# A change to a kernel

A Trainium2 kernel in Tile for eight cores. Each change is traced through the code before it is run; then its result is given, and at the end why.

## The inputs

From the reference program:

~~~python
kernel_name = 'mk_prb_d1_jaxref_r8_40f6f4'
~~~

The reference program's inputs, by name, type and shape, before any split over the cores:

~~~text
L0_attn_x: bfloat16 [2, 1024, 256]
L0_attn_Wq: bfloat16 [256, 256]
L0_attn_Wk: bfloat16 [64, 256]
L0_attn_Wv: bfloat16 [64, 256]
L0_attn_Wo: bfloat16 [256, 256]
L0_ffn_router_w: bfloat16 [256, 8]
L0_ffn_shared_gate: bfloat16 [256, 256]
L0_ffn_shared_up: bfloat16 [256, 256]
L0_ffn_shared_down: bfloat16 [256, 256]
L0_ffn_w_gate: bfloat16 [8, 256, 128]
L0_ffn_w_up: bfloat16 [8, 256, 128]
L0_ffn_w_down: bfloat16 [8, 128, 256]
~~~

## The kernel

This version passes the check below.

~~~python
import math
from contextlib import ExitStack
import numpy as np
import concourse.bass as bass
from concourse import mybir
BF = mybir.dt.bfloat16
F32 = mybir.dt.float32
I32 = mybir.dt.int32
ACT = mybir.ActivationFunctionType
ALU = mybir.AluOpType
AX = mybir.AxisListType
SCALE = 1.0 / math.sqrt(8.0)
EPS = 1e-5
LN_C = math.log(3.2 / math.sqrt(8.0))
NB = 2
SB = 3
MB = 1
FW = 264
def input_shard_spec():
    return {"L0_attn_x": ("core_a", None, None)}
def rope_table():
    inv = 1.0 / 10000.0 ** (np.arange(0, 8, 2, dtype=np.float32) / 8)
    fr = np.outer(np.arange(1024, dtype=np.float32), inv).astype(np.float32)
    emb = np.concatenate([fr, fr], -1).astype(np.float64)
    sin = np.sin(emb)
    sin[:, 0:4] *= -1.0
    t = np.concatenate([np.cos(emb), sin], -1).astype(np.float32)
    t = t.reshape(8, 128, 16).transpose(1, 0, 2)
    return np.ascontiguousarray(np.concatenate([t, t], 1).reshape(128, 256))
def kernel(tc, ins, outs):
    nc = tc.nc
    out = outs[0]
    x = ins["L0_attn_x"]
    tab = nc.inline_tensor(rope_table(), name="rope_tab")
    pid = nc.sync.partition_id()
    quarter = pid % 4
    with (
        tc.sbuf_pool(name="cst", bufs=1) as cp,
        tc.sbuf_pool(name="wrk", bufs=2) as wp,
        tc.psum_pool(name="psc", bufs=SB) as psc,
        tc.psum_pool(name="pacc", bufs=1) as pacc,
        tc.psum_pool(name="pm", bufs=MB) as pm,
        ExitStack() as stack,
    ):
        order = stack.enter_context(tc.manual_schedule(engines={mybir.EngineType.PE, mybir.EngineType.Activation}))
        nc.scalar.preload_act_table_set("natural_log_exp_and_others")
        xk = cp.tile([128, 8, 256], BF, name="xk")
        cs = cp.tile([128, 8, 16], F32, name="cs")
        def load_x(i):
            off = ((quarter + i) % 4) * 256 if i else quarter * 256
            nc.sync.dma_start(out=xk[:, 2 * i : 2 * i + 2, :], in_=x[0, bass.ds(off, 256), :].rearrange("(t p) f -> p t f", p=128))
        wkv = cp.tile([128, 256], BF, name="wkv")
        wq = cp.tile([128, 2, 256], BF, name="wq")
        nc.scalar.dma_start(out=wkv[0:64, :], in_=ins["L0_attn_Wk"][:, :])
        load_x(0)
        nc.scalar.dma_start(out=wq[:], in_=ins["L0_attn_Wq"].rearrange("(c p) f -> p c f", p=128))
        nc.sync.dma_start(out=cs[:].rearrange("p t f -> p (t f)"), in_=tab[:, bass.ds(quarter * 32, 128)])
        nc.scalar.dma_start(out=wkv[64:128, :], in_=ins["L0_attn_Wv"][:, :])
        for i in range(1, 4):
            load_x(i)
        wz = cp.tile([128, 512], BF, name="wz")
        nc.vector.memset(wz[:], 0.0)
        ones = cp.tile([128, 128], BF, name="ones")
        nc.vector.memset(ones[:], 1.0)
        idb = cp.tile([128, 128], BF, name="idb")
        nc.gpsimd.memset(idb[:], 0.0)
        nc.gpsimd.affine_select(
            out=idb[:], in_=idb[:], compare_op=ALU.not_equal, fill=1.0, base=0, pattern=[[-1, 128]], channel_multiplier=1
        )
        epst = cp.tile([128, 1], F32, name="epst")
        nc.vector.memset(epst[:], EPS)
        tiny = cp.tile([128, 1], F32, name="tiny")
        nc.vector.memset(tiny[:], 1e-12)
        Kp = cp.tile([128, 8, 2, 4, 32], BF, name="Kp")
        Qp = cp.tile([128, 2, 4, 2, 4, 32], BF, name="Qp")
        Va = cp.tile([128, 8, 8, 32], BF, name="Va")
        nc.vector.memset(Kp[:].rearrange("p a b c d -> p (a b c d)"), 0.0)
        nc.vector.memset(Kp[:, :, :, :, 8:9].rearrange("p a b c d -> p (a b c) d"), -1.0)
        nc.vector.memset(Qp[:, 0].rearrange("p b c d e -> p (b c d e)"), 0.0)
        def warm(n, cols=512):
            w = pacc.tile([128, 512], F32, name="warm", tag="acc")
            for _ in range(n):
                nc.tensor.matmul(w[:, 0:cols], lhsT=wz[:, 0:128], rhs=wz[:, 0:cols], start=True, stop=True)
        WT = cp.tile([128, 2, 384], BF, name="WT")
        ws = cp.tile([128, 384], F32, name="ws")
        wj = cp.tile([64, 256], F32, name="wj")
        wsq = cp.tile([64, 1], F32, name="wsq")
        bm = cp.tile([64, 8], F32, name="bm")
        bmw = cp.tile([64, 8], BF, name="bmw")
        kss = cp.tile([128, 8], F32, name="kss")
        stats = cp.tile([128, 8, 6], F32, name="stats")
        mv = cp.tile([128, 8, 2], F32, name="mv")
        lnv = cp.tile([128, 8, 1], F32, name="lnv")
        rstd = cp.tile([128, 8, 1], F32, name="rstd")
        negm = cp.tile([128, 8, 1], F32, name="negm")
        csr = cp.tile([128, 8, 16], F32, name="csr")
        def ln_stats(i):
            nc.vector.bn_stats(stats[:, i, :], xk[:, i])
            nc.vector.bn_aggr(mv[:, i, :], stats[:, i, :])
        def ln_finish(a, b):
            nc.scalar.activation(lnv[:, a:b, :], mv[:, a:b, 1:2], ACT.Ln, bias=epst[:])
            nc.scalar.activation(rstd[:, a:b, :], lnv[:, a:b, :], ACT.Exp, scale=-0.5)
            nc.vector.tensor_scalar(negm[:, a:b, :], mv[:, a:b, 0:1], -1.0, None, ALU.mult)
            nc.vector.tensor_tensor(csr[:, a:b, :], cs[:, a:b, :], rstd[:, a:b, :].broadcast_to([128, b - a, 16]), ALU.mult)
        xT = cp.tile([128, 8, 2, 128], BF, name="xT")
        def x_transpose(i0, n, eng):
            pt = psc.tile([128, n, 2, 128], BF, name="pt", tag="sc")
            for k in range(n):
                for ic in range(2):
                    nc.tensor.transpose(pt[:, k, ic, :], xk[:, i0 + k, ic * 128 : ic * 128 + 128], idb[:])
            o = xT[:, i0 : i0 + n].rearrange("p a b c -> p (a b c)")
            i = pt[:].rearrange("p a b c -> p (a b c)")
            if eng == "s":
                nc.scalar.copy(o, i)
            else:
                nc.vector.tensor_copy(o, i)
        def rope(eng, dst, src, c, n, tmp):
            shape = list(src.shape)
            cc = c[:, :, 0:8].unsqueeze(2).broadcast_to(shape)
            lo = c[:, :, 8:12].unsqueeze(2).broadcast_to(shape[:3] + [4])
            hi = c[:, :, 12:16].unsqueeze(2).broadcast_to(shape[:3] + [4])
            eng.tensor_tensor(tmp[0], src, cc, ALU.mult)
            eng.tensor_tensor(tmp[1][:, :, :, 0:4], src[:, :, :, 4:8], lo, ALU.mult)
            eng.tensor_tensor(tmp[1][:, :, :, 4:8], src[:, :, :, 0:4], hi, ALU.mult)
            eng.tensor_tensor(dst, tmp[0], tmp[1], ALU.add)
        KT = cp.tile([128, 8, 2, 128], BF, name="KT")
        own = {}
        def own_project(t, parts):
            po = psc.tile([128, NB, 512], F32, name="po", tag="sc")
            kq = cp.tile([128, 384], F32, name=f"kq{t}")
            own[t] = kq
            for ic in range(2):
                nc.tensor.matmul(po[:, 0, 0:384], lhsT=xT[:, t, ic, :], rhs=WT[:, ic, :], start=ic == 0, stop=ic == 1)
            return [
                lambda c0=c0, c1=c1: nc.vector.scalar_tensor_tensor(
                    kq[:, c0:c1], ws[:, c0:c1], negm[:, t, :], po[:, 0, c0:c1], ALU.mult, ALU.add
                )
                for c0, c1 in parts
            ]
        def k_rope(eng, k0, n, src):
            tk = wp.tile([128, 2, n, 8, 8], F32, name=f"tk{n}")
            rope(
                eng, Kp[:, k0 : k0 + n].rearrange("p k h g s -> p k (h g) s")[:, :, :, 0:8], src, csr[:, k0 : k0 + n, :], n, [tk[:, 0], tk[:, 1]]
            )
        def k_trans(k0, n, eng):
            pt = pm.tile([128, n, 2, 128], BF, name="ptk", tag="m")
            for k in range(n):
                for h in range(2):
                    nc.tensor.transpose(pt[:, k, h, :], Kp[:, k0 + k, h].rearrange("p g s -> p (g s)"), idb[:])
            o, i = KT[:, k0 : k0 + n].rearrange("p k h t -> p (k h t)"), pt[:].rearrange("p k h t -> p (k h t)")
            if eng == "v":
                nc.vector.tensor_copy(o, i)
            else:
                nc.scalar.copy(o, i)
        def v_scale(eng, k, src):
            eng.tensor_scalar(Va[:, k, :, 0:8], src.rearrange("p (h d) -> p h d", d=8), rstd[:, k, :], None, ALU.mult)
        def k_pair(k0):
            pk = pm.tile([128, 2, 128], F32, name="pk", tag="m")
            kc = wp.tile([128, 2, 128], F32, name="kc")
            for k in range(2):
                for ic in range(2):
                    nc.tensor.matmul(pk[:, k, :], lhsT=xT[:, k0 + k, ic, :], rhs=WT[:, ic, 0:128], start=ic == 0, stop=ic == 1)
            for k in range(2):
                nc.vector.scalar_tensor_tensor(kc[:, k, :], ws[:, 0:128], negm[:, k0 + k, :], pk[:, k, :], ALU.mult, ALU.add)
            k_rope(nc.vector, k0, 2, kc[:, :, 0:64].rearrange("p k (g d) -> p k g d", d=8))
            for k in range(2):
                v_scale(nc.gpsimd, k0 + k, kc[:, k, 64:128])
        QT = [[cp.tile([128, 4, 128], BF, name=f"QT{t}{h}") for h in range(2)] for t in range(2)]
        sbias = cp.tile([128, 2, 1], F32, name="sbias")
        def q_part(t, h0, nh):
            n = nh * 4
            src = own[t][:, 128 + h0 * 128 : 128 + (h0 + nh) * 128]
            qd = Qp[:, t, :, h0 : h0 + nh].rearrange("p r h g s -> p (h g) r s")
            sq = wp.tile([128, n * 4, 8], F32, name=f"sq{n}")
            s3 = src.rearrange("p (h d) -> p h d", d=8)
            nc.vector.tensor_tensor(sq[:], s3, s3, ALU.mult)
            q2 = wp.tile([128, n * 4], F32, name=f"q2{n}")
            nc.vector.tensor_reduce(q2[:], sq[:], AX.X, ALU.add)
            pr = wp.tile([128, n, 4], F32, name=f"pr{n}")
            nc.vector.tensor_tensor(
                pr[:], q2[:].rearrange("p (j r) -> p j r", r=4), kss[:, h0 * 4 : h0 * 4 + n].unsqueeze(2).broadcast_to([128, n, 4]), ALU.mult
            )
            lnp = wp.tile([128, n, 4], F32, name=f"lnp{n}")
            nc.scalar.activation(lnp[:], pr[:], ACT.Ln, bias=tiny[:])
            nc.scalar.activation(qd[:, :, :, 8], lnp[:], ACT.Exp, bias=sbias[:, t, :], scale=0.5)
            tq = wp.tile([128, 2, n, 4, 8], F32, name=f"tq{n}")
            c = csr[:, t : t + 1, :].broadcast_to([128, n, 16])
            rope(nc.vector, qd[:, :, :, 0:8], src.rearrange("p (j r d) -> p j r d", r=4, d=8), c, n, [tq[:, 0], tq[:, 1]])
        def q_trans(t, h, eng):
            pt = pm.tile([128, 4, 128], BF, name="ptq", tag="m")
            for r in range(4):
                nc.tensor.transpose(pt[:, r, :], Qp[:, t, r, h].rearrange("p g s -> p (g s)"), idb[:])
            if eng == "v":
                nc.vector.tensor_copy(QT[t][h][:], pt[:])
            else:
                nc.vector.tensor_copy(QT[t][h][:, 0:2], pt[:, 0:2])
                nc.scalar.copy(QT[t][h][:, 2:4], pt[:, 2:4])
        warm(9)
        nc.scalar.activation(wj[:], wkv[0:64, :], ACT.Square, accum_out=wsq[:])
        nc.vector.tensor_reduce(bm[:], idb[0:64, 0:64].rearrange("p (g d) -> p g d", d=8), AX.X, ALU.add)
        nc.vector.tensor_scalar(bmw[:], bm[:], wsq[:], None, ALU.mult)
        ln_stats(0)
        x_transpose(0, 1, "s")
        pw = psc.tile([128, 2, 384], BF, name="pw", tag="sc")
        def wq_transpose(oc):
            for ic in range(2):
                nc.tensor.transpose(pw[:, ic, 128 + oc * 128 : 256 + oc * 128], wq[:, oc, ic * 128 : ic * 128 + 128], idb[:])
        wq_transpose(0)
        for ic in range(2):
            nc.tensor.transpose(pw[:, ic, 0:128], wkv[:, ic * 128 : ic * 128 + 128], idb[:])
        nc.vector.tensor_copy(WT[:, :, 0:256], pw[:, :, 0:256])
        wq_transpose(1)
        nc.scalar.copy(WT[:, :, 256:384], pw[:, :, 256:384])
        ln_finish(0, 1)
        nc.vector.tensor_scalar(sbias[:, 0, :], lnv[:, 0, :], -0.5, LN_C, ALU.mult, ALU.add)
        pws = pm.tile([128, 512], F32, name="pws", tag="m")
        nc.tensor.matmul(pws[:, 384:392], lhsT=ones[0:64, :], rhs=bmw[:], start=True, stop=True)
        for c0, c1 in ((0, 256), (256, 384)):
            for ic in range(2):
                nc.tensor.matmul(pws[:, c0:c1], lhsT=ones[:], rhs=WT[:, ic, c0:c1], start=ic == 0, stop=ic == 1)
            nc.vector.tensor_copy(ws[:, c0:c1], pws[:, c0:c1])
        nc.vector.tensor_copy(kss[:], pws[:, 384:392])
        first = own_project(0, ((0, 128), (128, 256), (256, 384)))
        first[1]()
        first[0]()
        k_rope(nc.gpsimd, 0, 1, own[0][:, 0:64].rearrange("p (k g d) -> p k g d", k=1, d=8))
        q_part(0, 0, 1)
        x_transpose(1, 1, "v")
        x_transpose(2, 2, "s")
        k_trans(0, 1, "s")
        q_trans(0, 0, "both")
        first[2]()
        nc.gpsimd.memset(Va[:].rearrange("p a b c -> p (a b c)"), 0.0)
        nc.gpsimd.memset(Va[:, :, :, 8:9].rearrange("p a b d -> p (a b) d"), 1.0)
        v_scale(nc.gpsimd, 0, own[0][:, 64:128])
        nc.gpsimd.memset(Qp[:, 1].rearrange("p b c d e -> p (b c d e)"), 0.0)
        fin = [cp.tile([128, 256], BF, name="fin0"), cp.tile([128, FW], BF, name="fin1")]
        nc.gpsimd.memset(fin[1][:, 256:FW], 0.0)
        wo = cp.tile([128, 2, 256], BF, name="wo")
        rw = cp.tile([128, 2, 8], BF, name="rw")
        wg = cp.tile([128, 8, 2, 128], BF, name="wg")
        wu = cp.tile([128, 8, 2, 128], BF, name="wu")
        wd = cp.tile([128, 8, 256], BF, name="wd")
        sg = cp.tile([128, 2, 256], BF, name="sg")
        su = cp.tile([128, 2, 256], BF, name="su")
        sd = cp.tile([128, 2, 256], BF, name="sd")
        def ffn_loads():
            for w, src in (
                (rw[:], ins["L0_ffn_router_w"].rearrange("(c p) e -> p c e", p=128)),
                (wo[:], ins["L0_attn_Wo"].rearrange("(c p) f -> p c f", p=128)),
                (sg[:], ins["L0_ffn_shared_gate"].rearrange("(p c) f -> p c f", c=2)),
                (su[:], ins["L0_ffn_shared_up"].rearrange("(p c) f -> p c f", c=2)),
                (wg[:], ins["L0_ffn_w_gate"].rearrange("e (p c) f -> p e c f", c=2)),
                (wu[:], ins["L0_ffn_w_up"].rearrange("e (p c) f -> p e c f", c=2)),
                (wd[:], ins["L0_ffn_w_down"].rearrange("e p f -> p e f")),
                (sd[:], ins["L0_ffn_shared_down"].rearrange("(c p) f -> p c f", p=128)),
            ):
                corner = w[0:1, 0, 0:1] if len(w.shape) == 3 else w[0:1, 0, 0, 0:1]
                nc.gpsimd.tensor_copy(corner, csr[0:1, 0, 0:1])
                nc.gpsimd.dma_start(out=w, in_=src)
        wsr = cp.tile([128, 8], F32, name="wsr")
        res = cp.tile([128, 2, 256], F32, name="res")
        xn = cp.tile([128, 2, 256], BF, name="xn")
        xnT = cp.tile([128, 2, 256], BF, name="xnT")
        comb = cp.tile([128, 2, 8], BF, name="comb")
        hT = cp.tile([128, 10, 256], BF, name="hT")
        def ffn_prep():
            for t in range(2):
                nc.vector.tensor_scalar(xn[:, t, :], xk[:, t, :], negm[:, t, :], rstd[:, t, :], ALU.add, ALU.mult)
            pt = pm.tile([128, 2, 2, 128], BF, name="ptx", tag="m")
            for ic in range(2):
                for t in range(2):
                    nc.tensor.transpose(pt[:, ic, t, :], xn[:, t].rearrange("p (f c) -> p c f", c=2)[:, ic, :], idb[:])
            nc.vector.tensor_copy(xnT[:].rearrange("p a b -> p (a b)"), pt[:].rearrange("p a b c -> p (a b c)"))
        def router():
            pr = pm.tile([128, 3, 8], F32, name="prt", tag="m")
            for ic in range(2):
                nc.tensor.matmul(pr[:, 2, :], lhsT=ones[:], rhs=rw[:, ic, :], start=ic == 0, stop=ic == 1)
            for t in range(2):
                for ic in range(2):
                    nc.tensor.matmul(pr[:, t, :], lhsT=xT[:, t, ic, :], rhs=rw[:, ic, :], start=ic == 0, stop=ic == 1)
            nc.vector.tensor_copy(wsr[:], pr[:, 2, :])
            for t in range(2):
                lg = wp.tile([128, 8], F32, name="lg")
                nc.vector.scalar_tensor_tensor(lg[:], wsr[:], negm[:, t, :], pr[:, t, :], ALU.mult, ALU.add)
                nc.vector.tensor_scalar(lg[:], lg[:], rstd[:, t, :], None, ALU.mult)
                m8 = wp.tile([128, 8], F32, name="m8")
                nc.vector.max(m8[:], lg[:])
                nm = wp.tile([128, 1], F32, name="nm")
                nc.vector.tensor_scalar(nm[:], m8[:, 0:1], -1.0, None, ALU.mult)
                pe = wp.tile([128, 8], F32, name="pe")
                nc.scalar.activation(pe[:], lg[:], ACT.Exp, bias=nm[:])
                sm = wp.tile([128, 1], F32, name="sm")
                nc.vector.tensor_reduce(sm[:], pe[:], AX.X, ALU.add)
                rs = wp.tile([128, 1], F32, name="rs")
                nc.vector.reciprocal(rs[:], sm[:])
                mk = wp.tile([128, 8], F32, name="mk")
                nc.vector.tensor_scalar(mk[:], lg[:], m8[:, 1:2], 0.5, ALU.is_ge, ALU.mult)
                nc.vector.scalar_tensor_tensor(comb[:, t, :], pe[:], rs[:], mk[:], ALU.mult, ALU.mult)
        def ffn_block(b):
            pg = pm.tile([128, 2, 256], F32, name="pg", tag="m")
            for n, (w, s) in enumerate(((wg, sg), (wu, su))):
                for ic in range(2):
                    l = w[:, b, ic, :] if b < 8 else s[:, ic, (b - 8) * 128 : (b - 8) * 128 + 128]
                    nc.tensor.matmul(pg[:, n, :], lhsT=l, rhs=xnT[:, ic, :], start=ic == 0, stop=ic == 1)
            th = wp.tile([128, 256], F32, name="th")
            nc.scalar.activation(th[:], pg[:, 0, :], ACT.Tanh, scale=0.5)
            a = wp.tile([128, 256], F32, name="ag")
            nc.vector.scalar_tensor_tensor(a[:], th[:], 1.0, pg[:, 0, :], ALU.add, ALU.mult)
            if b >= 8:
                nc.vector.scalar_tensor_tensor(hT[:, b, :], a[:], 0.5, pg[:, 1, :], ALU.mult, ALU.mult)
                return
            h = wp.tile([128, 256], F32, name="hh")
            nc.vector.tensor_tensor(h[:], a[:], pg[:, 1, :], ALU.mult)
            hs[b] = h
        hs = {}
        def ffn_comb(b):
            h = hs.pop(b)
            pc = pm.tile([128, 256], F32, name="pc", tag="m")
            for t in range(2):
                nc.tensor.matmul(pc[:, t * 128 : t * 128 + 128], lhsT=comb[:, t, b : b + 1].broadcast_to([128, 128]), rhs=idb[:], start=True, stop=True)
            nc.vector.tensor_tensor(hT[:, b, :], h[:], pc[:], ALU.mult)
        def ffn_down(t):
            py = pm.tile([128, 256], F32, name="py", tag="m")
            for b in range(10):
                w = wd[:, b, :] if b < 8 else sd[:, b - 8, :]
                nc.tensor.matmul(py[:], lhsT=hT[:, b, t * 128 : t * 128 + 128], rhs=w, start=b == 0, stop=b == 9)
            nc.vector.tensor_tensor(res[:, t, :], py[:], xk[:, t, :], ALU.add)
        WoT = cp.tile([128, 2, 256], BF, name="WoT")
        def wo_prep():
            pt = pm.tile([128, 2, 2, 128], BF, name="ptw", tag="m")
            for fc in range(2):
                for oc in range(2):
                    nc.tensor.transpose(pt[:, fc, oc, :], wo[:, oc, fc * 128 : fc * 128 + 128], idb[:])
            nc.vector.tensor_copy(WoT[:].rearrange("p a b -> p (a b)"), pt[:].rearrange("p a b c -> p (a b c)"))
        units = [(0, 0), (0, 1), (1, 0), (1, 1)]
        items = [(u, kt, g) for u in range(4) for kt in range(8) for g in range(4)]
        aT = cp.tile([128, 2, 2, 128], BF, name="aT")
        good = cp.tile([128, 4, 16], BF, name="good")
        state = {}
        def finish_a(u, acc, last):
            ab = wp.tile([128, 4, 128], BF, name="ab")
            f = acc[:].rearrange("p (r q) -> p r q", r=4)
            if last:
                nc.vector.tensor_copy(ab[:, 0:2], f[:, 0:2])
                nc.scalar.copy(ab[:, 2:4], f[:, 2:4])
            else:
                nc.vector.tensor_copy(ab[:], f)
            state[u] = ab
        def finish_b(u, check):
            ab = state[u]
            pt = pm.tile([128, 4, 4, 32], BF, name="pta", tag="m")
            for r in range(4):
                nc.tensor.transpose(pt[:, r].rearrange("p g s -> p (g s)"), ab[:, r, :], idb[:])
            sums = wp.tile([128, 4, 4], F32, name="sums")
            nc.vector.tensor_copy(sums[:], pt[:, :, :, 8])
            rd = wp.tile([128, 4, 4], F32, name="rd")
            nc.vector.reciprocal(rd[:], sums[:])
            at = wp.tile([128, 4, 4, 8], BF, name="at")
            nc.vector.tensor_tensor(
                at[:].rearrange("p g r d -> p r g d"), pt[:, :, :, 0:8], rd[:].unsqueeze(3).broadcast_to([128, 4, 4, 8]), ALU.mult
            )
            state[u] = at
            if check:
                low = wp.tile([128, 16], F32, name="low")
                sf = sums[:].rearrange("p a b -> p (a b)")
                nc.gpsimd.tensor_scalar(low[:], sf, 1e-30, None, ALU.is_ge)
                high = wp.tile([128, 16], F32, name="high")
                nc.gpsimd.tensor_scalar(high[:], sf, 1e30, None, ALU.is_le)
                nc.gpsimd.tensor_tensor(good[:, u, :], low[:], high[:], ALU.mult)
        def finish_c(u):
            t, h = units[u]
            p2 = pm.tile([128, 128], BF, name="pta2", tag="m")
            nc.tensor.transpose(p2[:], state.pop(u)[:].rearrange("p g r d -> p (g r d)"), idb[:])
            nc.vector.tensor_copy(aT[:, t, h, :], p2[:])
        def flag():
            pf = pm.tile([128, 64], F32, name="pf", tag="m")
            nc.tensor.matmul(pf[:], lhsT=ones[:], rhs=good[:].rearrange("p a b -> p (a b)"), start=True, stop=True)
            gm = wp.tile([128, 1], F32, name="gm")
            nc.vector.tensor_reduce(gm[:], pf[:], AX.X, ALU.min)
            nc.vector.tensor_scalar(fin[1][:, 256:257], gm[:], 127.5, None, ALU.is_lt)
        def project(t):
            po = pm.tile([128, 256], F32, name="pop", tag="m")
            for h in range(2):
                nc.tensor.matmul(po[:], lhsT=aT[:, t, h, :], rhs=WoT[:, h, :], start=h == 0, stop=h == 1)
            nc.vector.tensor_tensor(fin[t][:, 0:256], po[:], res[:, t, :], ALU.add)
        def send(t, every):
            with tc.collective(replica_groups=[list(range(8))], shared_outs=[every[:]], sems=1) as cc:
                (recv,) = cc.sems
                inc = cc.remote_dma_broadcast_einops(every[:], fin[t][:], remote_sem=recv, repeat="R p f -> S p R f")
                cc.wait_inc(recv, inc, acquire=[every[:]])
            o = out[:, :, :].flatten().rearrange("(r t p f) -> t p r f", t=2, p=128, f=256)[t]
            for b in range(2):
                (nc.sync if b == 0 else nc.scalar).dma_start(out=o[:, 4 * b : 4 * b + 4], in_=every[:, 4 * b : 4 * b + 4, 0:256])
        def attention(extra):
            acc = {}
            pbuf = {}
            def chunk(c):
                its = items[c * NB : c * NB + NB]
                n = len(its)
                s = psc.tile([128, NB, 512], F32, name="s", tag="sc")
                for i, (u, kt, g) in enumerate(its):
                    t, h = units[u]
                    nc.tensor.matmul(
                        s[:, i, :],
                        lhsT=KT[32 * g : 32 * g + 32, kt, h, :],
                        rhs=QT[t][h][32 * g : 32 * g + 32].rearrange("p r q -> p (r q)"),
                        start=True,
                        stop=True,
                    )
                p = wp.tile([128, NB, 512], BF, name="pexp", bufs=6)
                nc.scalar.activation(p[:, 0:n].rearrange("p a b -> p (a b)"), s[:, 0:n].rearrange("p a b -> p (a b)"), ACT.Exp, scale=SCALE)
                for i, it in enumerate(its):
                    pbuf[it] = (p, i)
            def pv(m):
                u, kt = divmod(m, 8)
                t, h = units[u]
                if kt == 0:
                    acc[u] = pacc.tile([128, 512], F32, name="acc", tag="acc")
                for g in range(4):
                    p, i = pbuf.pop((u, kt, g))
                    nc.tensor.matmul(
                        acc[u][32 * g : 32 * g + 32, :], lhsT=Va[:, kt, 4 * h + g, :], rhs=p[:, i, :], start=kt == 0, stop=kt == 7, tile_position=(0, 32 * g)
                    )
                if kt == 7:
                    finish_a(u, acc.pop(u), u == 3)
            for m in range(32):
                for i, pos in enumerate("ab"):
                    chunk(2 * m + i)
                    for f in extra.get((m, pos), ()):
                        f()
                if m:
                    pv(m - 1)
            pv(31)
        every = [cp.tile([128, 8, 256], BF, name="every0"), cp.tile([128, 8, FW], BF, name="every1")]
        extra = {}
        def add(m, pos, *fs):
            extra.setdefault((m, pos), []).extend(fs)
        def tile1():
            for f in own_project(1, ((0, 384),)):
                f()
            k_rope(nc.vector, 1, 1, own[1][:, 0:64].rearrange("p (k g d) -> p k g d", k=1, d=8))
            v_scale(nc.gpsimd, 1, own[1][:, 64:128])
        def stats1():
            ln_stats(1)
            ln_finish(1, 2)
            nc.vector.tensor_scalar(sbias[:, 1, :], lnv[:, 1, :], -0.5, LN_C, ALU.mult, ALU.add)
        def rest_stats():
            for i in range(2, 8):
                ln_stats(i)
            ln_finish(2, 8)
        add(0, "a", stats1, tile1, ffn_loads)
        add(0, "b", rest_stats, lambda: k_trans(1, 1, "v"))
        add(1, "a", lambda: k_pair(2), lambda: x_transpose(4, 2, "v"))
        add(1, "b", lambda: k_trans(2, 2, "v"), lambda: x_transpose(6, 2, "v"))
        add(2, "a", lambda: k_pair(4), lambda: q_part(0, 1, 1))
        add(3, "a", lambda: k_trans(4, 2, "v"))
        add(3, "b", lambda: k_pair(6), lambda: q_part(1, 0, 2))
        add(4, "b", lambda: k_trans(6, 2, "v"))
        add(5, "a", lambda: q_trans(0, 1, "v"))
        add(5, "b", ffn_prep)
        add(6, "a", wo_prep)
        add(6, "b", router)
        for i in range(2):
            add(7 + i, "b", lambda i=i: ffn_block(8 + i))
        for b in range(8):
            add(9 + 2 * b, "b", lambda b=b: ffn_block(b))
            add(10 + 2 * b, "b", lambda b=b: ffn_comb(b))
        add(11, "a", lambda: finish_b(0, True))
        add(13, "a", lambda: finish_c(0), lambda: q_trans(1, 0, "v"))
        add(15, "a", lambda: q_trans(1, 1, "v"))
        add(19, "a", lambda: finish_b(1, True))
        add(21, "a", lambda: finish_c(1))
        add(26, "a", lambda: finish_b(2, True))
        add(26, "b", lambda: ffn_down(0))
        add(27, "a", lambda: finish_c(2))
        add(27, "b", lambda: ffn_down(1))
        add(28, "b", lambda: project(0), lambda: send(0, every[0]))
        attention(extra)
        finish_b(3, True)
        finish_c(3)
        project(1)
        flag()
        send(1, every[1])
        stack.close()
        bad = cp.tile([1, 1], I32, name="bad")
        nc.vector.tensor_reduce(bad[:], every[1][0:1, :, 256:257], AX.XY, ALU.max)
        redo = nc.values_load(bad[0:1, 0:1], min_val=0, max_val=1)
        with tc.If(redo > 0):
            for t in range(2):
                for h in range(2):
                    for g in range(4):
                        for r in range(4):
                            s = psc.tile([128, NB, 512], F32, name="smax", tag="sc")
                            for n in range(2):
                                nc.tensor.matmul(
                                    s[:, n, :],
                                    lhsT=QT[t][h][32 * g : 32 * g + 8, r, :],
                                    rhs=KT[32 * g : 32 * g + 8, 4 * n : 4 * n + 4, h, :],
                                    start=True,
                                    stop=True,
                                )
                            nc.vector.tensor_reduce(Qp[:, t, r, h, g, 8:9], s[:, 0:2].rearrange("p a b -> p (a b)"), AX.X, ALU.max)
                for h in range(2):
                    q_trans(t, h, "v")
            redo_extra = {}
            for u in range(3):
                redo_extra[8 * u + 9, "b"] = [lambda u=u: (finish_b(u, False), finish_c(u))]
            attention(redo_extra)
            finish_b(3, False)
            finish_c(3)
            for t in range(2):
                project(t)
                send(t, every[t])
~~~

## The check

Each version is built for the chip and then run in the instruction-level simulator with its race detector on. The run must end, and the outputs must be finite and agree with the reference within bounds. A version can fail by a data race, a semaphore race, a deadlock, NaN or inf, wrong values, a read of memory that it has not written, or a refusal by the build. The simulator fills memory that was never written with NaN and refuses most reads of bytes that still belong to an earlier tile. Tile gives a tile its slot at its first write; tiles of one tag take their slots in the order in which the code first writes them, while other ready work may be reordered; a deadlock over slots is found when the kernel is built.

## Change 1, to the kernel above

~~~diff
--- before.py
+++ after.py
@@ -42,7 +42,7 @@
         tc.psum_pool(name="pm", bufs=MB) as pm,
         ExitStack() as stack,
     ):
-        order = stack.enter_context(tc.manual_schedule(engines={mybir.EngineType.PE, mybir.EngineType.Activation}))
+        order = stack.enter_context(tc.manual_schedule())
         nc.scalar.preload_act_table_set("natural_log_exp_and_others")
         xk = cp.tile([128, 8, 256], BF, name="xk")
         cs = cp.tile([128, 8, 16], F32, name="cs")
@@ -55,9 +55,28 @@
         load_x(0)
         nc.scalar.dma_start(out=wq[:], in_=ins["L0_attn_Wq"].rearrange("(c p) f -> p c f", p=128))
         nc.sync.dma_start(out=cs[:].rearrange("p t f -> p (t f)"), in_=tab[:, bass.ds(quarter * 32, 128)])
-        nc.scalar.dma_start(out=wkv[64:128, :], in_=ins["L0_attn_Wv"][:, :])
+        nc.sync.dma_start(out=wkv[64:128, :], in_=ins["L0_attn_Wv"][:, :])
         for i in range(1, 4):
             load_x(i)
+        wo = cp.tile([128, 2, 256], BF, name="wo")
+        rw = cp.tile([128, 2, 8], BF, name="rw")
+        wg = cp.tile([128, 8, 2, 128], BF, name="wg")
+        wu = cp.tile([128, 8, 2, 128], BF, name="wu")
+        wd = cp.tile([128, 8, 256], BF, name="wd")
+        sg = cp.tile([128, 2, 256], BF, name="sg")
+        su = cp.tile([128, 2, 256], BF, name="su")
+        sd = cp.tile([128, 2, 256], BF, name="sd")
+        for w, src in (
+            (rw, ins["L0_ffn_router_w"].rearrange("(c p) e -> p c e", p=128)),
+            (wo, ins["L0_attn_Wo"].rearrange("(c p) f -> p c f", p=128)),
+            (sg, ins["L0_ffn_shared_gate"].rearrange("(p c) f -> p c f", c=2)),
+            (su, ins["L0_ffn_shared_up"].rearrange("(p c) f -> p c f", c=2)),
+            (wg, ins["L0_ffn_w_gate"].rearrange("e (p c) f -> p e c f", c=2)),
+            (wu, ins["L0_ffn_w_up"].rearrange("e (p c) f -> p e c f", c=2)),
+            (wd, ins["L0_ffn_w_down"].rearrange("e p f -> p e f")),
+            (sd, ins["L0_ffn_shared_down"].rearrange("(c p) f -> p c f", p=128)),
+        ):
+            nc.sync.dma_start(out=w[:], in_=src)
         wz = cp.tile([128, 512], BF, name="wz")
         nc.vector.memset(wz[:], 0.0)
         ones = cp.tile([128, 128], BF, name="ones")
@@ -97,11 +116,15 @@
         def ln_stats(i):
             nc.vector.bn_stats(stats[:, i, :], xk[:, i])
             nc.vector.bn_aggr(mv[:, i, :], stats[:, i, :])
-        def ln_finish(a, b):
+        def ln_log(a, b):
+            nc.vector.tensor_scalar(negm[:, a:b, :], mv[:, a:b, 0:1], -1.0, None, ALU.mult)
             nc.scalar.activation(lnv[:, a:b, :], mv[:, a:b, 1:2], ACT.Ln, bias=epst[:])
+        def ln_exp(a, b):
             nc.scalar.activation(rstd[:, a:b, :], lnv[:, a:b, :], ACT.Exp, scale=-0.5)
-            nc.vector.tensor_scalar(negm[:, a:b, :], mv[:, a:b, 0:1], -1.0, None, ALU.mult)
+            if a < 2:
+                nc.vector.tensor_scalar(sbias[:, a, :], lnv[:, a, :], -0.5, LN_C, ALU.mult, ALU.add)
             nc.vector.tensor_tensor(csr[:, a:b, :], cs[:, a:b, :], rstd[:, a:b, :].broadcast_to([128, b - a, 16]), ALU.mult)
+        sbias = cp.tile([128, 2, 1], F32, name="sbias")
         xT = cp.tile([128, 8, 2, 128], BF, name="xT")
         def x_transpose(i0, n, eng):
             pt = psc.tile([128, n, 2, 128], BF, name="pt", tag="sc")
@@ -124,19 +147,15 @@
             eng.tensor_tensor(tmp[1][:, :, :, 4:8], src[:, :, :, 0:4], hi, ALU.mult)
             eng.tensor_tensor(dst, tmp[0], tmp[1], ALU.add)
         KT = cp.tile([128, 8, 2, 128], BF, name="KT")
-        own = {}
-        def own_project(t, parts):
-            po = psc.tile([128, NB, 512], F32, name="po", tag="sc")
-            kq = cp.tile([128, 384], F32, name=f"kq{t}")
-            own[t] = kq
+        own, own_ps = {}, {}
+        def own_project(t, c0, c1):
+            if t not in own:
+                own_ps[t] = psc.tile([128, NB, 512], F32, name="po", tag="sc")
+                own[t] = cp.tile([128, 384], F32, name=f"kq{t}")
             for ic in range(2):
-                nc.tensor.matmul(po[:, 0, 0:384], lhsT=xT[:, t, ic, :], rhs=WT[:, ic, :], start=ic == 0, stop=ic == 1)
-            return [
-                lambda c0=c0, c1=c1: nc.vector.scalar_tensor_tensor(
-                    kq[:, c0:c1], ws[:, c0:c1], negm[:, t, :], po[:, 0, c0:c1], ALU.mult, ALU.add
-                )
-                for c0, c1 in parts
-            ]
+                nc.tensor.matmul(own_ps[t][:, 0, c0:c1], lhsT=xT[:, t, ic, :], rhs=WT[:, ic, c0:c1], start=ic == 0, stop=ic == 1)
+        def own_center(t, c0, c1):
+            nc.vector.scalar_tensor_tensor(own[t][:, c0:c1], ws[:, c0:c1], negm[:, t, :], own_ps[t][:, 0, c0:c1], ALU.mult, ALU.add)
         def k_rope(eng, k0, n, src):
             tk = wp.tile([128, 2, n, 8, 8], F32, name=f"tk{n}")
             rope(
@@ -154,38 +173,45 @@
                 nc.scalar.copy(o, i)
         def v_scale(eng, k, src):
             eng.tensor_scalar(Va[:, k, :, 0:8], src.rearrange("p (h d) -> p h d", d=8), rstd[:, k, :], None, ALU.mult)
+        pair = {}
         def k_pair(k0):
             pk = pm.tile([128, 2, 128], F32, name="pk", tag="m")
             kc = wp.tile([128, 2, 128], F32, name="kc")
             for k in range(2):
                 for ic in range(2):
-                    nc.tensor.matmul(pk[:, k, :], lhsT=xT[:, k0 + k, ic, :], rhs=WT[:, ic, 0:128], start=ic == 0, stop=ic == 1)
+                    nc.tensor.matmul(pk[:, k, :], lhsT=xT[:, k0 + k, ic, :], rhs=WT[:, ic, 256:384], start=ic == 0, stop=ic == 1)
             for k in range(2):
-                nc.vector.scalar_tensor_tensor(kc[:, k, :], ws[:, 0:128], negm[:, k0 + k, :], pk[:, k, :], ALU.mult, ALU.add)
+                nc.vector.scalar_tensor_tensor(kc[:, k, :], ws[:, 256:384], negm[:, k0 + k, :], pk[:, k, :], ALU.mult, ALU.add)
+            pair[k0] = kc
+        def k_pair_rope(k0):
+            kc = pair[k0]
             k_rope(nc.vector, k0, 2, kc[:, :, 0:64].rearrange("p k (g d) -> p k g d", d=8))
             for k in range(2):
                 v_scale(nc.gpsimd, k0 + k, kc[:, k, 64:128])
         QT = [[cp.tile([128, 4, 128], BF, name=f"QT{t}{h}") for h in range(2)] for t in range(2)]
-        sbias = cp.tile([128, 2, 1], F32, name="sbias")
-        def q_part(t, h0, nh):
-            n = nh * 4
-            src = own[t][:, 128 + h0 * 128 : 128 + (h0 + nh) * 128]
-            qd = Qp[:, t, :, h0 : h0 + nh].rearrange("p r h g s -> p (h g) r s")
-            sq = wp.tile([128, n * 4, 8], F32, name=f"sq{n}")
-            s3 = src.rearrange("p (h d) -> p h d", d=8)
+        lnp = {}
+        def q_src(t, h):
+            return own[t][:, (1 - h) * 128 : (2 - h) * 128]
+        def q_log(t, h):
+            sq = wp.tile([128, 16, 8], F32, name="sq")
+            s3 = q_src(t, h).rearrange("p (h d) -> p h d", d=8)
             nc.vector.tensor_tensor(sq[:], s3, s3, ALU.mult)
-            q2 = wp.tile([128, n * 4], F32, name=f"q2{n}")
+            q2 = wp.tile([128, 16], F32, name="q2")
             nc.vector.tensor_reduce(q2[:], sq[:], AX.X, ALU.add)
-            pr = wp.tile([128, n, 4], F32, name=f"pr{n}")
+            pr = wp.tile([128, 4, 4], F32, name="pr")
             nc.vector.tensor_tensor(
-                pr[:], q2[:].rearrange("p (j r) -> p j r", r=4), kss[:, h0 * 4 : h0 * 4 + n].unsqueeze(2).broadcast_to([128, n, 4]), ALU.mult
+                pr[:], q2[:].rearrange("p (j r) -> p j r", r=4), kss[:, h * 4 : h * 4 + 4].unsqueeze(2).broadcast_to([128, 4, 4]), ALU.mult
             )
-            lnp = wp.tile([128, n, 4], F32, name=f"lnp{n}")
-            nc.scalar.activation(lnp[:], pr[:], ACT.Ln, bias=tiny[:])
-            nc.scalar.activation(qd[:, :, :, 8], lnp[:], ACT.Exp, bias=sbias[:, t, :], scale=0.5)
-            tq = wp.tile([128, 2, n, 4, 8], F32, name=f"tq{n}")
-            c = csr[:, t : t + 1, :].broadcast_to([128, n, 16])
-            rope(nc.vector, qd[:, :, :, 0:8], src.rearrange("p (j r d) -> p j r d", r=4, d=8), c, n, [tq[:, 0], tq[:, 1]])
+            lnp[t, h] = wp.tile([128, 4, 4], F32, name="lnp", bufs=4)
+            nc.scalar.activation(lnp[t, h][:], pr[:], ACT.Ln, bias=tiny[:])
+        def q_dst(t, h):
+            return Qp[:, t, :, h].rearrange("p r g s -> p g r s")
+        def q_exp(t, h):
+            nc.scalar.activation(q_dst(t, h)[:, :, :, 8], lnp[t, h][:], ACT.Exp, bias=sbias[:, t, :], scale=0.5)
+        def q_rope(t, h):
+            tq = wp.tile([128, 2, 4, 4, 8], F32, name="tq")
+            c = csr[:, t : t + 1, :].broadcast_to([128, 4, 16])
+            rope(nc.vector, q_dst(t, h)[:, :, :, 0:8], q_src(t, h).rearrange("p (j r d) -> p j r d", r=4, d=8), c, 4, [tq[:, 0], tq[:, 1]])
         def q_trans(t, h, eng):
             pt = pm.tile([128, 4, 128], BF, name="ptq", tag="m")
             for r in range(4):
@@ -195,69 +221,59 @@
             else:
                 nc.vector.tensor_copy(QT[t][h][:, 0:2], pt[:, 0:2])
                 nc.scalar.copy(QT[t][h][:, 2:4], pt[:, 2:4])
-        warm(9)
+        Q1, Q0, K, V = (0, 128), (128, 256), (256, 320), (320, 384)
+        warm(6)
         nc.scalar.activation(wj[:], wkv[0:64, :], ACT.Square, accum_out=wsq[:])
         nc.vector.tensor_reduce(bm[:], idb[0:64, 0:64].rearrange("p (g d) -> p g d", d=8), AX.X, ALU.add)
         nc.vector.tensor_scalar(bmw[:], bm[:], wsq[:], None, ALU.mult)
-        ln_stats(0)
-        x_transpose(0, 1, "s")
         pw = psc.tile([128, 2, 384], BF, name="pw", tag="sc")
         def wq_transpose(oc):
             for ic in range(2):
-                nc.tensor.transpose(pw[:, ic, 128 + oc * 128 : 256 + oc * 128], wq[:, oc, ic * 128 : ic * 128 + 128], idb[:])
+                nc.tensor.transpose(pw[:, ic, 128 - oc * 128 : 256 - oc * 128], wq[:, oc, ic * 128 : ic * 128 + 128], idb[:])
+        for ic in range(2):
+            nc.tensor.transpose(pw[:, ic, 256:320], wkv[0:64, ic * 128 : ic * 128 + 128], idb[0:64, 0:64])
         wq_transpose(0)
-        for ic in range(2):
-            nc.tensor.transpose(pw[:, ic, 0:128], wkv[:, ic * 128 : ic * 128 + 128], idb[:])
-        nc.vector.tensor_copy(WT[:, :, 0:256], pw[:, :, 0:256])
-        wq_transpose(1)
-        nc.scalar.copy(WT[:, :, 256:384], pw[:, :, 256:384])
-        ln_finish(0, 1)
-        nc.vector.tensor_scalar(sbias[:, 0, :], lnv[:, 0, :], -0.5, LN_C, ALU.mult, ALU.add)
+        nc.vector.tensor_copy(WT[:, :, 128:320], pw[:, :, 128:320])
+        warm(2, 256)
         pws = pm.tile([128, 512], F32, name="pws", tag="m")
-        nc.tensor.matmul(pws[:, 384:392], lhsT=ones[0:64, :], rhs=bmw[:], start=True, stop=True)
-        for c0, c1 in ((0, 256), (256, 384)):
+        def w_sums(c0, c1):
             for ic in range(2):
                 nc.tensor.matmul(pws[:, c0:c1], lhsT=ones[:], rhs=WT[:, ic, c0:c1], start=ic == 0, stop=ic == 1)
-            nc.vector.tensor_copy(ws[:, c0:c1], pws[:, c0:c1])
+        nc.tensor.matmul(pws[:, 384:392], lhsT=ones[0:64, :], rhs=bmw[:], start=True, stop=True)
+        x_transpose(0, 1, "s")
+        w_sums(128, 320)
+        ln_stats(0)
+        ln_log(0, 1)
+        ln_exp(0, 1)
+        nc.vector.tensor_copy(ws[:, 128:320], pws[:, 128:320])
         nc.vector.tensor_copy(kss[:], pws[:, 384:392])
-        first = own_project(0, ((0, 128), (128, 256), (256, 384)))
-        first[1]()
-        first[0]()
-        k_rope(nc.gpsimd, 0, 1, own[0][:, 0:64].rearrange("p (k g d) -> p k g d", k=1, d=8))
-        q_part(0, 0, 1)
-        x_transpose(1, 1, "v")
-        x_transpose(2, 2, "s")
-        k_trans(0, 1, "s")
-        q_trans(0, 0, "both")
-        first[2]()
+        own_project(0, 128, 320)
+        wq_transpose(1)
+        for ic in range(2):
+            nc.tensor.transpose(pw[:, ic, 320:384], wkv[64:128, ic * 128 : ic * 128 + 128], idb[64:128, 64:128])
+        own_center(0, *K)
+        k_rope(nc.gpsimd, 0, 1, own[0][:, 256:320].rearrange("p (k g d) -> p k g d", k=1, d=8))
+        own_center(0, *Q0)
+        q_log(0, 0)
+        q_exp(0, 0)
+        q_rope(0, 0)
+        nc.scalar.copy(WT[:, :, 0:128], pw[:, :, 0:128])
+        nc.scalar.copy(WT[:, :, 320:384], pw[:, :, 320:384])
+        x_transpose(1, 1, "s")
+        warm(4, 256)
+        pkq = pm.tile([128, 6, 128], BF, name="pkq", tag="m")
+        for h in range(2):
+            nc.tensor.transpose(pkq[:, h, :], Kp[:, 0, h].rearrange("p g s -> p (g s)"), idb[:])
+        for r in range(4):
+            nc.tensor.transpose(pkq[:, 2 + r, :], Qp[:, 0, r, 0].rearrange("p g s -> p (g s)"), idb[:])
+        nc.scalar.copy(KT[:, 0], pkq[:, 0:2])
+        nc.vector.tensor_copy(QT[0][0][:, 0:2], pkq[:, 2:4])
+        nc.scalar.copy(QT[0][0][:, 2:4], pkq[:, 4:6])
         nc.gpsimd.memset(Va[:].rearrange("p a b c -> p (a b c)"), 0.0)
         nc.gpsimd.memset(Va[:, :, :, 8:9].rearrange("p a b d -> p (a b) d"), 1.0)
-        v_scale(nc.gpsimd, 0, own[0][:, 64:128])
         nc.gpsimd.memset(Qp[:, 1].rearrange("p b c d e -> p (b c d e)"), 0.0)
         fin = [cp.tile([128, 256], BF, name="fin0"), cp.tile([128, FW], BF, name="fin1")]
         nc.gpsimd.memset(fin[1][:, 256:FW], 0.0)
-        wo = cp.tile([128, 2, 256], BF, name="wo")
-        rw = cp.tile([128, 2, 8], BF, name="rw")
-        wg = cp.tile([128, 8, 2, 128], BF, name="wg")
-        wu = cp.tile([128, 8, 2, 128], BF, name="wu")
-        wd = cp.tile([128, 8, 256], BF, name="wd")
-        sg = cp.tile([128, 2, 256], BF, name="sg")
-        su = cp.tile([128, 2, 256], BF, name="su")
-        sd = cp.tile([128, 2, 256], BF, name="sd")
-        def ffn_loads():
-            for w, src in (
-                (rw[:], ins["L0_ffn_router_w"].rearrange("(c p) e -> p c e", p=128)),
-                (wo[:], ins["L0_attn_Wo"].rearrange("(c p) f -> p c f", p=128)),
-                (sg[:], ins["L0_ffn_shared_gate"].rearrange("(p c) f -> p c f", c=2)),
-                (su[:], ins["L0_ffn_shared_up"].rearrange("(p c) f -> p c f", c=2)),
-                (wg[:], ins["L0_ffn_w_gate"].rearrange("e (p c) f -> p e c f", c=2)),
-                (wu[:], ins["L0_ffn_w_up"].rearrange("e (p c) f -> p e c f", c=2)),
-                (wd[:], ins["L0_ffn_w_down"].rearrange("e p f -> p e f")),
-                (sd[:], ins["L0_ffn_shared_down"].rearrange("(c p) f -> p c f", p=128)),
-            ):
-                corner = w[0:1, 0, 0:1] if len(w.shape) == 3 else w[0:1, 0, 0, 0:1]
-                nc.gpsimd.tensor_copy(corner, csr[0:1, 0, 0:1])
-                nc.gpsimd.dma_start(out=w, in_=src)
         wsr = cp.tile([128, 8], F32, name="wsr")
         res = cp.tile([128, 2, 256], F32, name="res")
         xn = cp.tile([128, 2, 256], BF, name="xn")
@@ -436,46 +452,57 @@
         extra = {}
         def add(m, pos, *fs):
             extra.setdefault((m, pos), []).extend(fs)
+        def rest_of_weights():
+            pr = pm.tile([128, 512], F32, name="pws2", tag="m")
+            for c0, c1 in ((0, 128), (320, 384)):
+                for ic in range(2):
+                    nc.tensor.matmul(pr[:, c0:c1], lhsT=ones[:], rhs=WT[:, ic, c0:c1], start=ic == 0, stop=ic == 1)
+            nc.vector.tensor_copy(ws[:, 320:384], pr[:, 320:384])
+            nc.vector.tensor_copy(ws[:, 0:128], pr[:, 0:128])
+            own_project(0, 0, 128)
+            own_project(0, 320, 384)
+            own_center(0, *V)
+            v_scale(nc.gpsimd, 0, own[0][:, 320:384])
         def tile1():
-            for f in own_project(1, ((0, 384),)):
-                f()
-            k_rope(nc.vector, 1, 1, own[1][:, 0:64].rearrange("p (k g d) -> p k g d", k=1, d=8))
-            v_scale(nc.gpsimd, 1, own[1][:, 64:128])
-        def stats1():
-            ln_stats(1)
-            ln_finish(1, 2)
-            nc.vector.tensor_scalar(sbias[:, 1, :], lnv[:, 1, :], -0.5, LN_C, ALU.mult, ALU.add)
-        def rest_stats():
-            for i in range(2, 8):
-                ln_stats(i)
-            ln_finish(2, 8)
-        add(0, "a", stats1, tile1, ffn_loads)
-        add(0, "b", rest_stats, lambda: k_trans(1, 1, "v"))
-        add(1, "a", lambda: k_pair(2), lambda: x_transpose(4, 2, "v"))
-        add(1, "b", lambda: k_trans(2, 2, "v"), lambda: x_transpose(6, 2, "v"))
-        add(2, "a", lambda: k_pair(4), lambda: q_part(0, 1, 1))
-        add(3, "a", lambda: k_trans(4, 2, "v"))
-        add(3, "b", lambda: k_pair(6), lambda: q_part(1, 0, 2))
-        add(4, "b", lambda: k_trans(6, 2, "v"))
-        add(5, "a", lambda: q_trans(0, 1, "v"))
+            own_project(1, 0, 384)
+            own_center(1, 256, 384)
+            k_rope(nc.vector, 1, 1, own[1][:, 256:320].rearrange("p (k g d) -> p k g d", k=1, d=8))
+            v_scale(nc.gpsimd, 1, own[1][:, 320:384])
+        def each(f, *args):
+            return [lambda a=a: f(*a) for a in args]
+        ln_stats(1)
+        ln_log(1, 2)
+        ln_exp(1, 2)
+        add(0, "a", tile1, rest_of_weights)
+        add(0, "b", *each(k_trans, (1, 1, "v")), *each(own_center, (0, 0, 128), (1, 0, 256)), *each(x_transpose, (2, 2, "v")))
+        add(0, "b", *each(ln_stats, (2,), (3,)), *each(ln_log, (2, 4)), *each(k_pair, (2,)))
+        add(1, "a", *each(ln_exp, (2, 4)), *each(k_pair_rope, (2,)), *each(x_transpose, (4, 2, "v")))
+        add(1, "b", *each(k_trans, (2, 2, "v")), *each(ln_stats, (4,), (5,)), *each(ln_log, (4, 6)), *each(k_pair, (4,)))
+        add(2, "a", *each(ln_exp, (4, 6)), *each(k_pair_rope, (4,)), *each(x_transpose, (6, 2, "v")))
+        add(2, "b", *each(k_trans, (4, 2, "v")), *each(ln_stats, (6,), (7,)), *each(ln_log, (6, 8)))
+        add(3, "a", *each(ln_exp, (6, 8)), *each(k_pair, (6,)), *each(k_pair_rope, (6,)))
+        add(3, "b", *each(q_log, (0, 1)))
+        add(4, "a", *each(k_trans, (6, 2, "v")), *each(q_exp, (0, 1)), *each(q_rope, (0, 1)))
+        add(4, "b", *each(q_log, (1, 0)), *each(q_log, (1, 1)))
+        add(5, "a", *each(q_trans, (0, 1, "v")), *each(q_exp, (1, 0), (1, 1)))
         add(5, "b", ffn_prep)
         add(6, "a", wo_prep)
         add(6, "b", router)
         for i in range(2):
-            add(7 + i, "b", lambda i=i: ffn_block(8 + i))
+            add(7 + i, "b", *each(ffn_block, (8 + i,)))
         for b in range(8):
-            add(9 + 2 * b, "b", lambda b=b: ffn_block(b))
-            add(10 + 2 * b, "b", lambda b=b: ffn_comb(b))
-        add(11, "a", lambda: finish_b(0, True))
-        add(13, "a", lambda: finish_c(0), lambda: q_trans(1, 0, "v"))
-        add(15, "a", lambda: q_trans(1, 1, "v"))
-        add(19, "a", lambda: finish_b(1, True))
-        add(21, "a", lambda: finish_c(1))
-        add(26, "a", lambda: finish_b(2, True))
-        add(26, "b", lambda: ffn_down(0))
-        add(27, "a", lambda: finish_c(2))
-        add(27, "b", lambda: ffn_down(1))
-        add(28, "b", lambda: project(0), lambda: send(0, every[0]))
+            add(9 + 2 * b, "b", *each(ffn_block, (b,)))
+            add(10 + 2 * b, "b", *each(ffn_comb, (b,)))
+        add(11, "a", *each(q_rope, (1, 0), (1, 1)), *each(finish_b, (0, True)))
+        add(13, "a", *each(finish_c, (0,)), *each(q_trans, (1, 0, "v")))
+        add(15, "a", *each(q_trans, (1, 1, "v")))
+        add(19, "a", *each(finish_b, (1, True)))
+        add(21, "a", *each(finish_c, (1,)))
+        add(26, "a", *each(finish_b, (2, True)))
+        add(26, "b", *each(ffn_down, (0,)))
+        add(27, "a", *each(finish_c, (2,)))
+        add(27, "b", *each(ffn_down, (1,)))
+        add(28, "b", *each(project, (0,)), *each(send, (0, every[0])))
         attention(extra)
         finish_b(3, True)
         finish_c(3)
~~~

### Trace

1. The diff, hunk by hunk:
 - `tc.manual_schedule()` now has no engine list.
 - The Wv load moves from `nc.scalar` to `nc.sync`. The eight FFN weight tiles and their loads move to the front, on `nc.sync`, and lose the corner copies.
 - `ln_finish` splits into `ln_log` and `ln_exp`, with the `sbias` write folded in. The `sbias` tile moves up.
 - `own_project(t, c0, c1)` and `own_center(t, c0, c1)` replace the closure list. Tile `po` (tag `sc`) lives in `own_ps`.
 - `k_pair` uses columns 256:384. `k_pair_rope` is split off.
 - `q_part` splits into `q_log`, `q_exp` and `q_rope`. `lnp` gets `bufs=4`.
 - The column layout of `WT`, `ws` and `kq` becomes Q1 0:128, Q0 128:256, K 256:320, V 320:384.
 - The prologue is rewritten: `pw` transposes in parts, `w_sums(128, 320)`, and one `pkq` tile (tag `m`).
 - The `add(...)` table is rewritten, with `rest_of_weights` and `tile1`.

2. Loads. `wkv[64:128]` is written from `nc.sync` and first read by the late transposes `wkv[64:128, ...]`. The FFN tiles are each written whole by one DMA, and their readers come later, from (6,"a") on. No corner copy is needed for a write. The tiles are the same eight as before, so SBUF does not grow through them. This closes.

3. Layout. `wq_transpose(oc)` writes `pw[:, ic, 128 - oc*128 : 256 - oc*128]`: oc=0 gives 128:256 and oc=1 gives 0:128. The K transposes write 256:320 and the V transposes 320:384. `q_src` takes `(1 - h)*128`, so h=0 reads 128:256 and h=1 reads 0:128. `k_pair` takes 256:384, so `kc` holds K in 0:64 and V in 64:128, as `k_pair_rope` reads it. The layout is consistent.

4. Are the half-height transposes legal? `wkv[0:64, 128 cols]` with `idb[0:64, 0:64]` gives a [128, 64] output. `wkv[64:128]` with `idb[64:128, 64:128]` starts both operands at partition 64, and that diagonal block is an identity. The PSUM page of the Trainium skill warns that two TensorE writes from different row tiles into one bank × quadrant collide. Between the rows 0:64 transposes and the rows 64:128 transposes stand `wq_transpose(0)`, several full-height matmuls and `wq_transpose(1)`, which use all 128 rows. Among them `w_sums(128, 320)` waits for the vector copy of `pw` into `WT`, and that copy waits for the rows 0:64 transposes, so these are complete before the rows 64:128 ones are issued. The last dimension holds 64 bf16 elements, an even count starting on a 4-byte boundary, so the transpose's word pairing is harmless.

5. Accumulation bits in `po`. `own_project(0, 128, 320)` completes both ic steps, and only later does `own_project(0, 0, 128)` issue `start=True` in the same bank. The Trainium skill's PSUM page says that `first_mm` clears bits and leaves data. No group is open across another, so columns 128:320 stay intact. `pws` has the same pattern: 384:392 finishes before 128:320 starts.

6. Slots of tag `sc`, with three buffers. First writes in order: `pw`, `pt`(0), `po`0, `pt`(1), s0, `po`1, s1. `pt`(1) can take the slot of `pt`(0), freed by the scalar copy. s0 takes that of `pw`, whose last readers are the two scalar copies of `WT`. `po`1 takes that of `pt`(1), and s1 takes that of s0, freed by the exp of chunk 0. `po`0 and `po`1 are freed by the `own_center` calls in (0,"b"), which come before `x_transpose(2, 2, "v")`. No wait points forward. Tag `m`, with one buffer: `pws` is freed by the `kss` copy before `pkq`, and `pkq` by its three copies before `pws2`. This closes too.

7. In-order prologue on all engines. Vector: `bm`, `bmw` (needs `wsq` from scalar), the `WT` copy (needs PE transposes), `ln_stats(0)`, then the `ws[:, 128:320]` copy and `kss`. PE needs `bmw` and `WT[:, :, 128:320]`, both earlier. Scalar runs Square, the `xT` copy, Ln, Exp, the Ln and Exp of `q_log`/`q_exp`, then the `WT` copies. `own_center(0, *K)` and `own_center(0, *Q0)` read `ws` 256:320 and 128:256, both inside 128:320. There is no cycle.

8. Who writes `ws[:, 320:384]`? The prologue has one `ws` write: `nc.vector.tensor_copy(ws[:, 128:320], pws[:, 128:320])`. The rest is in `rest_of_weights`: `nc.vector.tensor_copy(ws[:, 320:384], pr[:, 320:384])` and the copy of 0:128. The table says `add(0, "a", tile1, rest_of_weights)`, and the loop `for f in extra.get((m, pos), ())` runs `tile1` first.

9. What does `tile1` read? `own_project(1, 0, 384)` uses all of `WT`, and all three parts of `WT` are written by then. Next comes `own_center(1, 256, 384)`, which is `scalar_tensor_tensor(own[1][:, 256:384], ws[:, 256:384], negm[:, 1, :], ...)`. It reads `ws` columns 256:384, and columns 320:384 have no writer so far. The write comes later on the same vector queue, and `manual_schedule()` keeps code order there. Could Tile turn it into a read after the write? Its dependencies follow code order, so the pair is a write after a read. The `ws` tile is in `cst` with one buffer and its own name, so no earlier pass fills it. The 64 columns are unwritten memory.

10. What follows: `own[1][:, 320:384]` becomes NaN × `negm` + `po`, and `v_scale(nc.gpsimd, 1, own[1][:, 320:384])` carries it into `Va[:, 1]`, which every `pv` for kt=1 uses. A NaN would reach the outputs if the read itself were not caught.

11. Remaining table. `own_center(1, 0, 256)` runs in (0,"b"), after `rest_of_weights`. `k_pair(2)`, also in (0,"b"), reads `ws[:, 256:384]` once it is complete. `KT[:, 1]` is ready by (0,"b") for chunk 2. `KT` 2 and 3 come at (1,"b") for m=2, 4 and 5 at (2,"b") for m=4, and 6 and 7 at (4,"a") for m=6. `Va[:, 0]` is written in `rest_of_weights` before `pv(0)` at m=1. `lnp[1, 0]` and `lnp[1, 1]` sit among four buffers and are read at (5,"a"). These are in order.

12. Weighing. One fault stands, certain on every schedule: vector reads `ws[:, 320:384]` in `tile1` before `rest_of_weights` writes it. The unwritten read comes first and the NaN is its consequence, so the forecast is a read of memory never written, with NaN as the second choice.

Verdict before the run: it reads memory that it has not written, or goes out of bounds (chance of passing: 3 in 100).

### Result

The version read memory that it had not written, or went out of bounds.

~~~text
concourse.bass_interp.WorkerFailure: Worker process crashed during simulation: 1 (exit code 1), 2 (exit code 1), 3 (exit code 1), 4 (exit code 1), 5 (exit code 1), 6 (exit code 1), 7 (exit code 1), 8 (exit code 1)
Worker 1 raised RuntimeError: Attempt to read data for sbuf tensor ws_162 (id: 27) accessed memory that's partially uninitialized
(The other workers' errors are in this exception's `raised`, and on stderr.)
~~~

## Trying a fix

Steps 8 and 9 found it: the message's partly uninitialized `ws_162` is tile `ws`, whose columns 320:384 `tile1` reads before `rest_of_weights` writes them. The table line sets the order, so swapping its two entries supplies the write first. No other printed reader of `ws` precedes its writer.

~~~diff
--- before.py
+++ after.py
@@ -474,5 +474,5 @@
         ln_log(1, 2)
         ln_exp(1, 2)
-        add(0, "a", tile1, rest_of_weights)
+        add(0, "a", rest_of_weights, tile1)
         add(0, "b", *each(k_trans, (1, 1, "v")), *each(own_center, (0, 0, 128), (1, 0, 256)), *each(x_transpose, (2, 2, "v")))
         add(0, "b", *each(ln_stats, (2,), (3,)), *each(ln_log, (2, 4)), *each(k_pair, (2,)))
~~~

With `rest_of_weights` first, all 384 columns of `ws` are written before `own_center(1, 256, 384)`. Its only new tile, `pws2`, follows `pkq` in tag `m` as before and is freed by the two `ws` copies; `po` of tile 0 already holds its slot, and the order of first writes in tag `sc` stays. `Va[:, 0]` and `Va[:, 1]` still precede their `pv` calls. The remaining risk is a later fault that the early crash hid. Chance of passing: 90 in 100.

The patched version passed the check.

The patched version passed, so filling `ws` before `tile1` was enough, and no later fault that the check can see was hidden behind the crash; it was not run on a chip. The patch cures the fault: the V columns hold the true weight sums when `own_center(1, 256, 384)` reads them. It keeps every other line of the change and gives up only the place of `tile1` ahead of the late weight sums.

## Why change 1 failed

A tile's dependencies follow the order in which the code issues its accesses, so Tile does not make a read wait for a write that is issued later. Before the change, the prologue loop over `((0, 256), (256, 384))` filled all of `ws` before any `own_project`.

A chip would be harmed too (not run): leftover SBUF bytes, scaled by `negm[:, 1, :]`, would enter `own[1][:, 320:384]` and the result.

The trace in hindsight. Steps 8 and 9 decided it, and both hold. Step 9 partly rests on a guess, "`manual_schedule()` keeps code order there", since its definition is not printed; the finding does not need it, because the later write depends on the earlier read. The patched version keeps the half-height transposes, the split `po` groups and the slot use of steps 4 to 6, so the simulator accepts those. That settles nothing about them on a chip.

To carry over. When a change splits the filling of one tile into an early part and a late part, list for each column range its writer and its first reader in call order, including the argument order of deferred callbacks such as those given to `add`.
